# Table build moved to DMA and GPSIMD, three leading fills gathered straight from the inputs, statically unrolled gather stream, and a later first refill turn

A Trainium2 kernel in raw Bass, reviewed for correctness before it was run.

## The reference

~~~python
import numpy as np
import jax
import jax.numpy as jnp
def _softmax(x, axis=-1):
    return jax.nn.softmax(x, axis=axis)
def _gelu(x):
    return jax.nn.gelu(x, approximate=True)
def _silu(x):
    return jax.nn.silu(x)
def _sigmoid(x):
    return jax.nn.sigmoid(x)
def _layernorm(x, axis=-1, eps=1e-05):
    m = jnp.mean(x, axis=axis, keepdims=True)
    v = jnp.var(x, axis=axis, keepdims=True)
    return (x - m) / jnp.sqrt(v + eps)
def _scatter_add(tgt, idx, src, axis=0):
    return tgt.at[idx].add(src)
def _segment_sum(src, seg, n):
    return jax.ops.segment_sum(src, seg, n)
kernel_name = 'mk_rec_standalone_d1_rec_r8_4e0ca1'
def setup_inputs(seed: int=0):
    np.random.seed(seed)
    _w = jnp.asarray
    def _rec_inputs():
        import jax
        import jax.numpy as jnp
        _rk = jax.random.key(seed)
        r_x = jnp.stack([jax.random.randint(jax.random.fold_in(jax.random.fold_in(_rk, 1), 0), (2048,), 72, 99964, jnp.int32), jax.random.randint(jax.random.fold_in(jax.random.fold_in(_rk, 1), 1), (2048,), 78, 99917, jnp.int32), jax.random.randint(jax.random.fold_in(jax.random.fold_in(_rk, 1), 2), (2048,), 131, 99898, jnp.int32), jax.random.randint(jax.random.fold_in(jax.random.fold_in(_rk, 1), 3), (2048,), 78, 99862, jnp.int32), jax.random.randint(jax.random.fold_in(jax.random.fold_in(_rk, 1), 4), (2048,), 17, 99945, jnp.int32), jax.random.randint(jax.random.fold_in(jax.random.fold_in(_rk, 1), 5), (2048,), 152, 99949, jnp.int32), jax.random.randint(jax.random.fold_in(jax.random.fold_in(_rk, 1), 6), (2048,), 81, 99775, jnp.int32), jax.random.randint(jax.random.fold_in(jax.random.fold_in(_rk, 1), 7), (2048,), 79, 99885, jnp.int32), jax.random.randint(jax.random.fold_in(jax.random.fold_in(_rk, 1), 8), (2048,), 71, 99987, jnp.int32), jax.random.randint(jax.random.fold_in(jax.random.fold_in(_rk, 1), 9), (2048,), 29, 99954, jnp.int32), jax.random.randint(jax.random.fold_in(jax.random.fold_in(_rk, 1), 10), (2048,), 28, 99945, jnp.int32), jax.random.randint(jax.random.fold_in(jax.random.fold_in(_rk, 1), 11), (2048,), 55, 99939, jnp.int32), jax.random.randint(jax.random.fold_in(jax.random.fold_in(_rk, 1), 12), (2048,), 18, 99907, jnp.int32), jax.random.randint(jax.random.fold_in(jax.random.fold_in(_rk, 1), 13), (2048,), 3, 99946, jnp.int32), jax.random.randint(jax.random.fold_in(jax.random.fold_in(_rk, 1), 14), (2048,), 6, 99946, jnp.int32), jax.random.randint(jax.random.fold_in(jax.random.fold_in(_rk, 1), 15), (2048,), 190, 99935, jnp.int32), jax.random.randint(jax.random.fold_in(jax.random.fold_in(_rk, 1), 16), (2048,), 96, 99865, jnp.int32), jax.random.randint(jax.random.fold_in(jax.random.fold_in(_rk, 1), 17), (2048,), 20, 99964, jnp.int32), jax.random.randint(jax.random.fold_in(jax.random.fold_in(_rk, 1), 18), (2048,), 45, 99917, jnp.int32), jax.random.randint(jax.random.fold_in(jax.random.fold_in(_rk, 1), 19), (2048,), 32, 99942, jnp.int32), jax.random.randint(jax.random.fold_in(jax.random.fold_in(_rk, 1), 20), (2048,), 1, 99938, jnp.int32), jax.random.randint(jax.random.fold_in(jax.random.fold_in(_rk, 1), 21), (2048,), 5, 99978, jnp.int32), jax.random.randint(jax.random.fold_in(jax.random.fold_in(_rk, 1), 22), (2048,), 1, 12483, jnp.int32), jax.random.randint(jax.random.fold_in(jax.random.fold_in(_rk, 1), 23), (2048,), 131, 99973, jnp.int32), jax.random.randint(jax.random.fold_in(jax.random.fold_in(_rk, 1), 24), (2048,), 46, 99986, jnp.int32), jax.random.randint(jax.random.fold_in(jax.random.fold_in(_rk, 1), 25), (2048,), 11, 12488, jnp.int32), jax.random.randint(jax.random.fold_in(jax.random.fold_in(_rk, 1), 26), (2048,), 22, 99973, jnp.int32), jax.random.randint(jax.random.fold_in(jax.random.fold_in(_rk, 1), 27), (2048,), 33, 99714, jnp.int32), jax.random.randint(jax.random.fold_in(jax.random.fold_in(_rk, 1), 28), (2048,), 39, 99987, jnp.int32), jax.random.randint(jax.random.fold_in(jax.random.fold_in(_rk, 1), 29), (2048,), 97, 99990, jnp.int32), jax.random.randint(jax.random.fold_in(jax.random.fold_in(_rk, 1), 30), (2048,), 15, 99971, jnp.int32), jax.random.randint(jax.random.fold_in(jax.random.fold_in(_rk, 1), 31), (2048,), 14, 99990, jnp.int32)], axis=0)
        return r_x
    r_x = _rec_inputs()
    def _L0_rec_setup():
        import jax, jax.numpy as jnp
        import numpy as np
        F = 32
        B = 256
        K = 64
        H = 64
        VOCAB = 12500
        key = jax.random.key(seed)
        ks = jax.random.split(key, 7)
        x = jax.random.randint(ks[0], (F, B), 0, VOCAB)
        emb_v = jax.random.normal(ks[1], (VOCAB, K), jnp.float32) * 0.05
        at_w = jax.random.normal(ks[2], (K, H), jnp.float32) * 0.1
        at_b = jnp.zeros((H,), jnp.float32)
        at_h = jax.random.normal(ks[3], (H, 1), jnp.float32) * 0.1
        p = jax.random.normal(ks[4], (K, 1), jnp.float32) * 0.1
        w0 = jnp.zeros((), jnp.float32)
        w1 = jax.random.normal(ks[5], (VOCAB, 1), jnp.float32) * 0.05
        return {'x': x, 'emb_v': emb_v, 'at_w': at_w, 'at_b': at_b, 'at_h': at_h, 'p': p, 'w0': w0, 'w1': w1}
    _L0_rec_all = _L0_rec_setup()
    _L0_rec_in = {k: v for k, v in _L0_rec_all.items() if k in ('emb_v', 'at_w', 'at_b', 'at_h', 'p', 'w0', 'w1')}
    del _L0_rec_all
    return {'r_x': r_x, 'L0_rec_emb_v': _L0_rec_in['emb_v'], 'L0_rec_at_w': _L0_rec_in['at_w'], 'L0_rec_at_b': _L0_rec_in['at_b'], 'L0_rec_at_h': _L0_rec_in['at_h'], 'L0_rec_p': _L0_rec_in['p'], 'L0_rec_w0': _L0_rec_in['w0'], 'L0_rec_w1': _L0_rec_in['w1']}
def reference(r_x, L0_rec_emb_v, L0_rec_at_w, L0_rec_at_b, L0_rec_at_h, L0_rec_p, L0_rec_w0, L0_rec_w1):
    import jax
    import jax.numpy as jnp
    def _L0_rec_ref(x, emb_v, at_w, at_b, at_h, p, w0, w1):
        import jax, jax.numpy as jnp
        import numpy as np
        F = 32
        B = 256
        K = 64
        H = 64
        VOCAB = 12500
        V = emb_v[x]
        iu, ju = np.triu_indices(F, k=1)
        VV = V[iu] * V[ju]
        hid = jax.nn.relu(jnp.einsum('pbk,kh->pbh', VV, at_w) + at_b)
        score = jnp.einsum('pbh,ho->pbo', hid, at_h)
        pooled = jnp.sum(VV * score, axis=0)
        at_fm_score = pooled @ p
        fm1 = w0 + jnp.sum(w1[x], axis=0)
        logit = at_fm_score + fm1
        prob = jax.nn.sigmoid(logit)
        return prob
    y = _L0_rec_ref(r_x, L0_rec_emb_v, L0_rec_at_w, L0_rec_at_b, L0_rec_at_h, L0_rec_p, L0_rec_w0, L0_rec_w1)
    return y
_drawn_inputs = setup_inputs
def setup_inputs(seed=0):
    import zlib
    import numpy as np
    out = dict(_drawn_inputs(seed))
    spreads = {'L0_rec_at_b': (0.0, 0.8)}
    factors = {'L0_rec_emb_v': 5.784,
     'L0_rec_at_w': 8.0,
     'L0_rec_at_h': 8.0,
     'L0_rec_p': 7.795,
     'L0_rec_w1': 7.883}
    for name, (base, spread) in spreads.items():
        noise = np.random.default_rng([zlib.crc32(name.encode()), seed]).standard_normal(out[name].shape)
        drawn = base * np.exp(spread * noise) if base else spread * noise
        out[name] = jnp.asarray(drawn.astype(out[name].dtype))
    for name, factor in factors.items():
        out[name] = (out[name] * factor).astype(out[name].dtype)
    return out
~~~

## The kernel before

This version passed the check below.

~~~python
from contextlib import ExitStack
import concourse.bass as bass
from concourse import mybir
FIELDS, BATCH, EMB, HID, VOCAB = 32, 2048, 64, 64, 12500
QUARTERS = 4
NB = BATCH // QUARTERS
NM = NB // QUARTERS
FILL_M = 4
FILLS = NM // FILL_M
GROUP = FILL_M * QUARTERS
TILES = 2 * FILL_M
GATHERS = 2 * TILES
STEPS = FIELDS // 4
ROUNDS = 2 * STEPS
COLS = GROUP * FIELDS
ORDER = [(s, g) for s in range(STEPS) for g in range(2)]
FIRST_ORDER = [(s, g) for g in range(2) for s in range(STEPS // 2)] + ORDER[ROUNDS // 2:]
TURN_BEFORE = 8
SCORED_AFTER = {3: (-1, (6, 7)), 7: (0, (0, 1)), 11: (0, (2, 3)), 15: (0, (4, 5))}
LAST_STEPS = (6, 7)
X_SLOTS, H_SLOTS, Z_SLOTS = 4, 4, 3
ROW = EMB + 1
EMB_AT, W1_AT = (1, 0), (0, EMB)
JOINT = EMB + 2
RUN = 8
CHUNKS = VOCAB // (128 * RUN)
MAIN = 128 * RUN * CHUNKS
TAIL_RUN = 4
TAIL = (VOCAB - MAIN) // TAIL_RUN
HALF_CHUNKS = ((0, CHUNKS // 2), (CHUNKS // 2, CHUNKS))
def segments(s):
    n = FIELDS - 1 - 2 * s
    return [(s, FIELDS - n, n, 0), (STEPS * 2 - 1 - s, n, FIELDS - n, GROUP * n)]
def z_slot(r):
    return (r if r < TURN_BEFORE else r + 1) % Z_SLOTS
TURN_SLOT = TURN_BEFORE % Z_SLOTS
def z_before(r):
    if r == 2:
        return -3
    if r < 2:
        return r - 2
    return r - 2 if TURN_BEFORE <= r < TURN_BEFORE + 2 else r - 3
def afm_kernel(nc, r_x, emb_v, at_w, at_b, at_h, p, w0, w1, out):
    fp32, bf16 = mybir.dt.float32, mybir.dt.bfloat16
    int32, uint32 = mybir.dt.int32, mybir.dt.uint32
    ALU = mybir.AluOpType
    ACT = mybir.ActivationFunctionType
    AX = mybir.AxisListType
    table = nc.dram_tensor("table", (VOCAB, JOINT), fp32, kind="Internal").ap()
    ctx = ExitStack()
    with ctx:
        def sb(name, shape, dt=fp32):
            return ctx.enter_context(nc.sbuf_tensor(name, shape, dt))
        def ps(name, shape):
            return ctx.enter_context(nc.psum_tensor(name, shape, fp32))
        def sem(name):
            return ctx.enter_context(nc.semaphore(name))
        w_sb = sb("w_sb", [128, HID])
        bias = sb("bias", [128, 1])
        hcol = sb("hcol", [128, 1])
        pcol = sb("pcol", [128, 1])
        pmask = sb("pmask", [128, 2])
        w0_sb = sb("w0_sb", [QUARTERS, 1])
        ident = sb("ident", [128, 128])
        score_w = sb("score_w", [128, FIELDS // 2, FIELDS])
        zeros = sb("zeros", [128, COLS], bf16)
        upper = sb("upper", [128, FIELDS])
        jrow_i = sb("jrow_i", [128, FIELDS], int32)
        prow_i = sb("prow_i", [128, 1], int32)
        bits_i = sb("bits_i", [128, 4], int32)
        row_i = sb("row_i", [128, 1])
        row_q = sb("row_q", [128, 1])
        pick_Q = sb("pick_Q", [128, QUARTERS])
        pick = sb("pick", [128, QUARTERS, 2 * QUARTERS - 1])
        idx_raw = sb("idx_raw", [128, NB], int32)
        idx = sb("idx", [128, NB], uint32)
        joint_idx = sb("joint_idx", [128, NB], uint32)
        idx_stage = [sb(f"idx_stage{i}", [128, QUARTERS, FILL_M], uint32) for i in range(2)]
        raw = sb("raw", [128, CHUNKS, RUN, EMB])
        raw_w1 = sb("raw_w1", [128, CHUNKS, RUN])
        joined = sb("joined", [128, CHUNKS, RUN, JOINT])
        tail = sb("tail", [TAIL, TAIL_RUN, JOINT])
        tail_w1 = sb("tail_w1", [TAIL, TAIL_RUN])
        rows = [sb(f"rows{i}", [128, TILES, 2, ROW]) for i in range(2)]
        V = [sb(f"V{i}", [128, 2 * GROUP, FIELDS]) for i in range(2)]
        pV = sb("pV", [128, 2 * GROUP, 2, 2, FIELDS // 2])
        X = sb("X", [128, X_SLOTS, 2, 2 * COLS])
        H = sb("H", [128, H_SLOTS, 2, 2 * COLS])
        gram = [sb(f"gram{i}", [128, GROUP, FIELDS]) for i in range(2)]
        prod = sb("prod", [128, GROUP, FIELDS])
        idx_wrap, idx_sum = [z[:, :, :].rearrange("p b j -> p (b j)") for z in (gram[0], prod)]
        part = sb("part", [128, FILLS * GROUP])
        w1_all = sb("w1_all", [128, QUARTERS, NM])
        y_sb = sb("y_sb", [QUARTERS, QUARTERS, NM])
        warm = sb("warm", [QUARTERS, 1])
        Z = ps("Z", [128, Z_SLOTS, 2, COLS])
        SG = [ps(f"SG{i}", [128, GROUP, FIELDS]) for i in range(2)]
        logit = SG[0][0:QUARTERS, :, :].rearrange("a b j -> a (b j)")
        idx_loaded = sem("idx_loaded")
        idx_chain = sem("idx_chain")
        idx_ready = sem("idx_ready")
        idx_staged = sem("idx_staged")
        raw_loaded = [sem(f"raw_loaded{k}") for k in range(2)]
        tail_loaded = sem("tail_loaded")
        tail_joined = sem("tail_joined")
        rows_joined = [sem(f"rows_joined{k}") for k in range(2)]
        table_stored = sem("table_stored")
        small_loaded = sem("small_loaded")
        iotas_ready = sem("iotas_ready")
        mask_chain = sem("mask_chain")
        consts_ready = sem("consts_ready")
        pmask_ready = sem("pmask_ready")
        score_w_cleared = sem("score_w_cleared")
        ident_cleared = sem("ident_cleared")
        ident_ready = sem("ident_ready")
        w1_first = sem("w1_first")
        first_rows = [sem(f"first_rows{g}") for g in range(2)]
        first_turned = sem("first_turned")
        first_v = sem("first_v")
        second_rows = sem("second_rows")
        rows_gathered = [sem(f"rows_gathered{i}") for i in range(2)]
        rows_turned = sem("rows_turned")
        w1_kept = sem("w1_kept")
        v_ready = sem("v_ready")
        pv_ready = sem("pv_ready")
        x_ready = sem("x_ready")
        z_ready = sem("z_ready")
        hid_ready = sem("hid_ready")
        scored = sem("scored")
        gram_ready = sem("gram_ready")
        gram_masked = sem("gram_masked")
        prod_ready = sem("prod_ready")
        part_ready = sem("part_ready")
        sigmoid_loaded = sem("sigmoid_loaded")
        logit_ready = sem("logit_ready")
        y_ready = sem("y_ready")
        y_stored = sem("y_stored")
        block = ctx.enter_context(nc.Block())
        def over_fills(eng, fill):
            fill(0, 0, True, False)
            with eng.Fori(1, FILLS - 2, 2) as t:
                fill(t, 1, False, False)
                fill(t + 1, 0, False, False)
            fill(FILLS - 1, (FILLS - 1) % 2, False, True)
        def gathered(t, parity):
            return 16 * GATHERS // 2 * (t - parity)
        @block.sync
        def _(sp):
            for q in range(QUARTERS):
                sp.dma_start(idx_raw[q * FIELDS:(q + 1) * FIELDS, :],
                             r_x[:, q * NB:(q + 1) * NB]).then_inc(idx_loaded, 16)
            def chunks(dram, c0, c1):
                return dram[0:MAIN, :].rearrange("(c p r) k -> p c r k", p=128, r=RUN)[:, c0:c1, :, :]
            last_rows = [dram[MAIN:VOCAB, :].rearrange("(p r) k -> p r k", r=TAIL_RUN) for dram in (emb_v, table)]
            for k, (c0, c1) in enumerate(HALF_CHUNKS):
                sp.dma_start(raw[:, c0:c1, :, :], chunks(emb_v, c0, c1)).then_inc(raw_loaded[k], 16)
                sp.dma_start(raw_w1[:, c0:c1, :], w1[0:MAIN, :].rearrange("(c p r) o -> p c (r o)", p=128, r=RUN)[:, c0:c1, :]
                             ).then_inc(raw_loaded[k], 16)
            sp.dma_start(tail[:, :, 1:1 + EMB], last_rows[0]).then_inc(tail_loaded, 16)
            sp.dma_start(tail_w1[:, :], w1[MAIN:VOCAB, :].rearrange("(p r) o -> p (r o)", r=TAIL_RUN)).then_inc(tail_loaded, 16)
            for g in range(2):
                sp.wait_ge(first_rows[g], 16 * GATHERS // 2)
            for k, (c0, c1) in enumerate(HALF_CHUNKS):
                sp.wait_ge(rows_joined[k], 3)
                sp.dma_start(chunks(table, c0, c1), joined[:, c0:c1, :, :]).then_inc(table_stored, 16)
            sp.wait_ge(tail_loaded, 32)
            sp.wait_ge(tail_joined, 2)
            sp.dma_start(last_rows[1], tail[:, :, :]).then_inc(table_stored, 16)
            sp.wait_ge(y_ready, 1)
            sp.dma_start(out.rearrange("(q a m) o -> a q (m o)", q=QUARTERS, a=QUARTERS), y_sb[:, :, :]).then_inc(y_stored, 16)
            sp.wait_ge(y_stored, 16)
        @block.gpsimd
        def _(pool):
            nc.gpsimd.iota(prow_i[:, :], pattern=[[0, 1]], base=0, channel_multiplier=1)
            nc.gpsimd.iota(jrow_i[:, :], pattern=[[1, FIELDS]], base=0, channel_multiplier=0).then_inc(iotas_ready, 1)
            nc.gpsimd.memset(ident[:, :], 0.0).then_inc(ident_cleared, 1)
            pool.wait_ge(ident_cleared, 1)
            nc.gpsimd.affine_select(out=ident[:, :], in_=ident[:, :], compare_op=ALU.not_equal, fill=1.0, base=0,
                                    pattern=[[-1, 128]], channel_multiplier=1).then_inc(ident_ready, 1)
            flat = table.rearrange("v (k o) -> (v k) o", o=1)
            def gather(t, parity, source):
                stage = idx_stage[parity]
                joint = source is flat
                nc.gpsimd.tensor_copy(stage[:, :, :],
                                      (joint_idx if joint else idx)[:, :].rearrange("p (a m) -> p a m", a=QUARTERS)[:, :, bass.ds(t * FILL_M, FILL_M)]
                                      ).then_inc(idx_staged, 1)
                pool.wait_ge(idx_staged, t + 1)
                pool.nop(nofuse=True)
                for g in range(2):
                    for m in range(FILL_M):
                        for half in range(2):
                            at = bass.IndirectOffsetOnAxis(ap=stage[:, 2 * half + g, m:m + 1], axis=0)
                            c0, c1 = (0, ROW) if joint else (EMB_AT[half], EMB_AT[half] + EMB)
                            arrived = rows_gathered[parity] if joint else (first_rows[g], second_rows)[t]
                            pool.indirect_dma_start(out=rows[parity][:, g * FILL_M + m, half, c0:c1], out_offset=None,
                                                    in_=source, in_offset=at).then_inc(arrived, 16)
            def gather_w1(t):
                for Q in range(QUARTERS):
                    for n in range(t * FILL_M, (t + 1) * FILL_M):
                        at = bass.IndirectOffsetOnAxis(ap=idx[:, Q * NM + n:Q * NM + n + 1], axis=0)
                        pool.indirect_dma_start(out=w1_all[:, Q, n:n + 1], out_offset=None, in_=w1,
                                                in_offset=at).then_inc(w1_first, 16)
            def refill(t, parity):
                pool.wait_ge(rows_turned, t - 2)
                pool.wait_ge(w1_kept, 2 * (t - 3))
                gather(t, parity, flat)
            pool.wait_ge(idx_ready, 1)
            gather(0, 0, emb_v)
            pool.wait_ge(idx_ready, 2)
            gather(1, 1, emb_v)
            pool.wait_ge(first_turned, 2)
            pool.wait_ge(idx_ready, 4)
            pool.wait_ge(table_stored, 16 * 3)
            gather(2, 0, flat)
            pool.wait_ge(rows_turned, 1)
            gather(3, 1, flat)
            with pool.Fori(4, FILLS - 1, 2) as t:
                refill(t, 0)
                refill(t + 1, 1)
            gather_w1(0)
            gather_w1(1)
        @block.vector
        def _(dve):
            dve.wait_ge(idx_loaded, 16 * QUARTERS)
            for k, (m0, m1) in enumerate(((0, FILL_M), (FILL_M, NM))):
                raws, wrap, total, ok = [z[:, :].rearrange("p (a m) -> p a m", a=QUARTERS)[:, :, m0:m1]
                                         for z in (idx_raw, idx_wrap, idx_sum, idx)]
                nc.vector.tensor_scalar(wrap, raws, 0.0, float(VOCAB), ALU.is_lt, ALU.mult).then_inc(idx_chain, 1)
                dve.wait_ge(idx_chain, 2 * k + 1)
                nc.vector.tensor_tensor(total, raws, wrap, ALU.add).then_inc(idx_chain, 1)
                dve.wait_ge(idx_chain, 2 * k + 2)
                nc.vector.tensor_scalar(ok, total, 0.0, float(VOCAB - 1), ALU.max, ALU.min).then_inc(idx_ready, 1)
            dve.wait_ge(idx_ready, 2)
            for half in range(2):
                cols = slice(half * 2 * NM, (half + 1) * 2 * NM)
                nc.vector.tensor_scalar(joint_idx[:, cols], idx[:, cols], float(JOINT), float(half), ALU.mult, ALU.add
                                        ).then_inc(idx_ready, 1)
            nc.vector.memset(zeros[:, :], 0.0)
            nc.vector.memset(score_w[:, :, :], 0.0).then_inc(score_w_cleared, 1)
            nc.vector.memset(pick[:, :, :], 0.0).then_inc(mask_chain, 1)
            dve.wait_ge(iotas_ready, 1)
            dve.wait_ge(mask_chain, 1)
            for Q in range(QUARTERS):
                nc.vector.memset(pick[32 * Q:32 * Q + 32, Q, QUARTERS - 1:QUARTERS], 1.0)
            nc.vector.tensor_scalar(bits_i[:, 0:1], prow_i[:, :], 15, 1, ALU.bitwise_and, ALU.logical_shift_left)
            nc.vector.tensor_scalar(bits_i[:, 1:2], prow_i[:, :], 4, 1, ALU.logical_shift_right, ALU.bitwise_and)
            nc.vector.tensor_scalar(bits_i[:, 2:3], prow_i[:, :], 4, 2, ALU.logical_shift_right, ALU.bitwise_and)
            nc.vector.tensor_scalar(bits_i[:, 3:4], prow_i[:, :], 6, None, ALU.logical_shift_right).then_inc(mask_chain, 1)
            dve.wait_ge(mask_chain, 2)
            nc.vector.tensor_tensor(row_i[:, :], bits_i[:, 0:1], bits_i[:, 1:2], ALU.add)
            nc.vector.tensor_tensor(row_q[:, :], bits_i[:, 2:3], bits_i[:, 3:4], ALU.add).then_inc(mask_chain, 1)
            dve.wait_ge(mask_chain, 3)
            nc.vector.tensor_scalar(upper[:, :], jrow_i[:, :], row_i[:, :], None, ALU.is_gt)
            nc.vector.tensor_scalar(pick_Q[:, :], jrow_i[:, 0:QUARTERS], row_q[:, :], None, ALU.is_equal).then_inc(mask_chain, 1)
            nc.vector.memset(pmask[:, :], 0.0).then_inc(mask_chain, 1)
            dve.wait_ge(small_loaded, 16 * 9)
            dve.wait_ge(score_w_cleared, 1)
            for half in range(2):
                rng = slice(64 * half, 64 * half + 64)
                for slot in range(FIELDS // 2):
                    c = half * (FIELDS // 2) + slot
                    last = nc.vector.tensor_copy(score_w[rng, slot, c:c + 1], hcol[rng, :])
            last.then_inc(consts_ready, 1)
            dve.wait_ge(mask_chain, 5)
            for half in range(2):
                rng = slice(64 * half, 64 * half + 64)
                last = nc.vector.tensor_copy(pmask[rng, half:half + 1], pcol[rng, :])
            last.then_inc(pmask_ready, 1)
            def mask_gram(t, parity):
                dve.wait_ge(gram_ready, t + 1)
                shape = [128, GROUP, FIELDS - 1]
                nc.vector.tensor_tensor(gram[parity][:, :, 1:FIELDS], SG[parity][:, :, 1:FIELDS],
                                        upper[:, 1:FIELDS].unsqueeze(1).to_broadcast(shape), ALU.mult
                                        ).then_inc(gram_masked, 1)
            def weigh(t, parity):
                dve.wait_ge(gram_masked, t + 1)
                dve.wait_ge(scored, STEPS * (t + 1))
                nc.vector.tensor_tensor(prod[:, :, 1:FIELDS], SG[parity][:, :, 1:FIELDS], gram[parity][:, :, 1:FIELDS],
                                        ALU.mult).then_inc(prod_ready, 1)
            def sum_pairs(t):
                dve.wait_ge(prod_ready, t + 1)
                nc.vector.tensor_reduce(part[:, bass.ds(t * GROUP, GROUP)], prod[:, :, 1:FIELDS], AX.X, ALU.add
                                        ).then_inc(part_ready, 1)
            def join(k):
                c0, c1 = HALF_CHUNKS[k]
                dve.wait_ge(raw_loaded[k], 32)
                for c in (0, 1 + EMB):
                    nc.vector.tensor_copy(joined[:, c0:c1, :, c], raw_w1[:, c0:c1, :]).then_inc(rows_joined[k], 1)
                nc.vector.tensor_copy(joined[:, c0:c1, :, 1:1 + EMB], raw[:, c0:c1, :, :]).then_inc(rows_joined[k], 1)
            def products(t, parity, first, last):
                if not first:
                    dve.wait_ge(v_ready, t)
                for r, (s, g) in enumerate(FIRST_ORDER if first else ORDER):
                    if first and r in (0, STEPS // 2):
                        dve.wait_ge(first_v, g + 1)
                    if r == 8:
                        mask_gram(t, parity)
                    if r == 10 and not first:
                        weigh(t - 1, 1 - parity)
                    if r == 12 and not first:
                        sum_pairs(t - 1)
                    if not first:
                        dve.wait_ge(z_ready, ROUNDS * t + r - 2 * X_SLOTS + 1)
                    elif s >= X_SLOTS:
                        dve.wait_ge(z_ready, FIRST_ORDER.index((s - X_SLOTS, g)) + 1)
                    for slot, j0, nj, c0 in segments(s):
                        shape = [128, 2, GROUP, nj]
                        b0, x0 = g * GROUP, g * COLS + c0
                        vj = V[parity][:, b0:b0 + GROUP, j0:FIELDS].unsqueeze(1).to_broadcast(shape)
                        vi = V[parity][:, b0:b0 + GROUP, 2 * slot:2 * slot + 2].rearrange("p b c -> p c b")
                        xo = X[:, s % X_SLOTS, :, x0:x0 + GROUP * nj].rearrange("p c (b j) -> p c b j", j=nj)
                        last_one = nc.vector.tensor_tensor(xo, vj, vi.unsqueeze(3).to_broadcast(shape), ALU.mult)
                    last_one.then_inc(x_ready, 1)
            join(0)
            over_fills(dve, products)
            weigh(FILLS - 1, (FILLS - 1) % 2)
            sum_pairs(FILLS - 1)
        @block.scalar
        def _(act):
            def keep_v(t, parity, slot, first):
                act.wait_ge(rows_turned, t)
                if not first:
                    act.wait_ge(x_ready, ROUNDS * (t - 1))
                    act.wait_ge(gram_ready, t - 1)
                nc.scalar.copy(V[parity][:, :, :], Z[:, slot, :, :].rearrange("p g (b f) -> p (g b) f", f=FIELDS)
                               ).then_inc(v_ready, 1)
            def keep_pv(t, parity, half):
                if isinstance(t, int) and t == 0:
                    act.wait_ge(first_v, 2)
                    act.wait_ge(pmask_ready, 1)
                else:
                    act.wait_ge(v_ready, t)
                    act.wait_ge(gram_ready, t)
                nc.scalar.activation(pV[:, :, half, :, :], V[parity][:, :, :].rearrange("p b (i c) -> p b c i", c=2),
                                     ACT.Copy, scale=pmask[:, half:half + 1]).then_inc(pv_ready, 1)
            def join(k):
                c0, c1 = HALF_CHUNKS[k]
                act.wait_ge(raw_loaded[k], 32)
                for c in (0, 1 + EMB):
                    nc.scalar.copy(joined[:, c0:c1, :, c], raw_w1[:, c0:c1, :]).then_inc(rows_joined[k], 1)
                nc.scalar.copy(joined[:, c0:c1, :, 1:1 + EMB], raw[:, c0:c1, :, :]).then_inc(rows_joined[k], 1)
            def keep_w1(t, parity):
                for half in range(2):
                    src = rows[parity][:, :, half, W1_AT[half]].rearrange("p (g m) -> p g m", g=2)
                    nc.scalar.copy(w1_all[:, 2 * half:2 * half + 2, bass.ds(t * FILL_M, FILL_M)], src
                                   ).then_inc(w1_kept, 1)
            for half in range(2):
                lo, hi = half * 64, half * 64 + 64
                nc.scalar.dma_start(pcol[lo:hi, :], p).then_inc(small_loaded, 16)
                nc.scalar.dma_start(bias[lo:hi, :], at_b.rearrange("(h o) -> h o", o=1)).then_inc(small_loaded, 16)
                nc.scalar.dma_start(hcol[lo:hi, :], at_h).then_inc(small_loaded, 16)
            nc.scalar.dma_start(w0_sb[:, :], w0.to_broadcast([QUARTERS, 1])).then_inc(small_loaded, 16)
            for half in range(2):
                nc.scalar.dma_start(w_sb[64 * half:64 * half + 64, :], at_w).then_inc(small_loaded, 16)
            act.wait_ge(small_loaded, 16 * 9)
            nc.scalar.activation(warm[:, :], w0_sb[:, :], ACT.Sigmoid).then_inc(sigmoid_loaded, 1)
            def first_keep_v(g):
                act.wait_ge(first_turned, g + 1)
                nc.scalar.copy(V[0][:, g * GROUP:(g + 1) * GROUP, :], SG[1][:, :, :]).then_inc(first_v, 1)
            join(1)
            act.wait_ge(tail_loaded, 32)
            for c in (0, 1 + EMB):
                nc.scalar.copy(tail[:, :, c], tail_w1[:, :]).then_inc(tail_joined, 1)
            first_keep_v(0)
            def relus(t, parity, first, last):
                for r in range(ROUNDS):
                    if not last:
                        if r == 8:
                            keep_v(t + 1, 1 - parity, TURN_SLOT, first)
                        if r == 10:
                            keep_pv(t + 1, 1 - parity, 0)
                        if r == 12 and not first:
                            keep_w1(t + 1, 1 - parity)
                        if r == 14:
                            keep_pv(t + 1, 1 - parity, 1)
                    if first and r == STEPS // 2:
                        first_keep_v(1)
                        for half in range(2):
                            keep_pv(0, 0, half)
                    act.wait_ge(z_ready, ROUNDS * t + r + 1)
                    s, g = (FIRST_ORDER if first else ORDER)[r]
                    if g == 0 and (not first or s >= H_SLOTS):
                        act.wait_ge(scored, STEPS * t + s - H_SLOTS + 1)
                    nc.scalar.activation(H[:, s % H_SLOTS, :, COLS * g:COLS * g + COLS], Z[:, z_slot(r), :, :], ACT.Relu,
                                         bias=bias[:, 0:1]).then_inc(hid_ready, 1)
            over_fills(act, relus)
            act.wait_ge(logit_ready, 1)
            nc.scalar.activation(y_sb[:, :, :].rearrange("a q m -> a m q"), logit.rearrange("a (m q) -> a m q", q=QUARTERS),
                                 ACT.Sigmoid, bias=w0_sb[:, 0:1]).then_inc(y_ready, 1)
        @block.tensor
        def _(pe):
            def turn(t, parity):
                if isinstance(t, int) and t == 1:
                    pe.wait_ge(second_rows, 16 * GATHERS)
                else:
                    pe.wait_ge(rows_gathered[parity], gathered(t, parity))
                embs = rows[parity][:, :, :, :].rearrange("p t h k -> p t (h k)")
                for g in range(2):
                    for m in range(FILL_M):
                        last = nc.tensor.transpose(Z[:, TURN_SLOT, g, 128 * m:128 * m + 128],
                                                   embs[:, g * FILL_M + m, 1:1 + 2 * EMB], ident[:, :])
                last.then_inc(rows_turned, 1)
            def first_turn(g):
                pe.wait_ge(first_rows[g], 16 * GATHERS // 2)
                if g == 1:
                    pe.wait_ge(first_v, 1)
                embs = rows[0][:, :, :, :].rearrange("p t h k -> p t (h k)")
                banked = SG[1][:, :, :].rearrange("p b f -> p (b f)")
                for m in range(FILL_M):
                    last = nc.tensor.transpose(banked[:, 128 * m:128 * m + 128],
                                               embs[:, g * FILL_M + m, 1:1 + 2 * EMB], ident[:, :])
                last.then_inc(first_turned, 1)
            def keep_busy(n):
                for _ in range(n):
                    nc.tensor.matmul(SG[0][0:32, :, :], zeros[:, 0:32], zeros[:, :].rearrange("p (b j) -> p b j", j=FIELDS),
                                     start=True, stop=True)
            def hidden(t, r, first, last):
                pe.wait_ge(x_ready, ROUNDS * t + r + 1)
                if r == TURN_BEFORE + 2 and not last:
                    pe.wait_ge(v_ready, t + 1)
                elif not first or r >= Z_SLOTS:
                    pe.wait_ge(hid_ready, ROUNDS * t + z_before(r) + 1)
                pe.nop(nofuse=True)
                s, g = (FIRST_ORDER if first else ORDER)[r]
                for half in range(2):
                    k = slice(64 * half, 64 * half + 64)
                    for par in range(2):
                        done = nc.tensor.matmul(Z[64 * par:64 * par + 64, z_slot(r), half, :], w_sb[k, :],
                                                X[k, s % X_SLOTS, par, COLS * g:COLS * g + COLS], start=True, stop=True)
                done.then_inc(z_ready, 1)
            def scores(t, parity, s):
                order = FIRST_ORDER if isinstance(t, int) and t == 0 else ORDER
                pe.wait_ge(hid_ready, ROUNDS * t + order.index((s, 1)) + 1)
                if s == 0:
                    pe.wait_ge(gram_masked, t + 1)
                for slot, j0, nj, c0 in segments(s):
                    for g in range(2):
                        for half in range(2):
                            at = 32 * (2 * g + half)
                            hid = H[:, s % H_SLOTS, half, g * COLS + c0:g * COLS + c0 + GROUP * nj]
                            last = nc.tensor.matmul(SG[parity][at:at + 32, :, j0:FIELDS], score_w[:, slot, :],
                                                    hid.rearrange("p (b j) -> p b j", j=nj),
                                                    start=(s == 0 and c0 == 0), stop=(s == STEPS - 1 and c0 > 0),
                                                    skip_group_check=True)
                last.then_inc(scored, 1)
            def grams(t, parity):
                pe.wait_ge(pv_ready, 2 * t + 2)
                if not (isinstance(t, int) and t <= 1):
                    pe.wait_ge(prod_ready, t - 1)
                for b in range(GROUP):
                    for g in range(2):
                        for half in range(2):
                            at = 32 * (2 * g + half)
                            last = nc.tensor.matmul(SG[parity][at:at + 32, b, :],
                                                    pV[:, g * GROUP + b, half, :, :].rearrange("p c i -> p (c i)"),
                                                    V[parity][:, g * GROUP + b, :], start=(b == 0), stop=(b == GROUP - 1),
                                                    skip_group_check=True)
                last.then_inc(gram_ready, 1)
            pe.wait_ge(ident_ready, 1)
            pe.wait_ge(consts_ready, 1)
            pe.wait_ge(small_loaded, 16 * 9)
            first_turn(0)
            keep_busy(8)
            def products(t, parity, first, last):
                for r in range(ROUNDS):
                    if r == TURN_BEFORE and not last:
                        pe.wait_ge(hid_ready, ROUNDS * t + TURN_BEFORE - Z_SLOTS + 1)
                        turn(t + 1, 1 - parity)
                    hidden(t, r, first, last)
                    if first and r == 3:
                        first_turn(1)
                    if first and r == 5:
                        grams(0, 0)
                    if r in SCORED_AFTER:
                        back, steps = SCORED_AFTER[r]
                        for s in steps:
                            if back == 0:
                                scores(t, parity, s)
                            elif not first:
                                scores(t - 1, 1 - parity, s)
                    if r == ROUNDS - 1 and not last:
                        grams(t + 1, 1 - parity)
            def linear_term():
                pe.wait_ge(prod_ready, FILLS - 1)
                pe.wait_ge(w1_first, 2 * 16 * GATHERS)
                pe.wait_ge(w1_kept, 2 * (FILLS - 2))
                by_q = logit.rearrange("a (m q) -> a q m", q=QUARTERS)
                for q in range(QUARTERS):
                    for Q in range(QUARTERS):
                        nc.tensor.matmul(by_q[:, q, :], pick[:, q, QUARTERS - 1 - Q:2 * QUARTERS - 1 - Q],
                                         w1_all[:, Q, :], start=(q == 0 and Q == 0), stop=False,
                                         skip_group_check=True)
            over_fills(pe, products)
            linear_term()
            for s in LAST_STEPS:
                scores(FILLS - 1, (FILLS - 1) % 2, s)
            for done, c0, c1 in ((FILLS - 1, 0, GROUP * (FILLS - 1)), (FILLS, GROUP * (FILLS - 1), GROUP * FILLS)):
                pe.wait_ge(part_ready, done)
                last = nc.tensor.matmul(logit[:, c0:c1], pick_Q[:, :], part[:, c0:c1],
                                        start=False, stop=True, skip_group_check=True)
            last.then_inc(logit_ready, 1)
_INS = ["r_x", "L0_rec_emb_v", "L0_rec_at_w", "L0_rec_at_b", "L0_rec_at_h", "L0_rec_p", "L0_rec_w0", "L0_rec_w1"]
def kernel(**inputs):
    import numpy as _np
    import concourse.bacc as _bacc
    from concourse import mybir as _mybir
    from concourse.bass_utils import run_bass_kernel_spmd as _run
    nc = _bacc.Bacc("TRN2", target_bir_lowering=False, num_devices=1)
    arrays, args = {}, []
    for name in _INS:
        a = _np.ascontiguousarray(inputs[name])
        if a.ndim == 0:
            a = a.reshape(1, 1)
        arrays[f"in_{name}_dram"] = a
        args.append(nc.dram_tensor(f"in_{name}_dram", a.shape, _mybir.dt.from_np(a.dtype), kind="ExternalInput").ap())
    out = nc.dram_tensor("out_dram", (BATCH, 1), _mybir.dt.float32, kind="ExternalOutput").ap()
    afm_kernel(nc, *args, out)
    r = _run(nc, [arrays], core_ids=[0])
    return r.results[0]["out_dram"]
~~~

## The change

The joint table (w1, embedding, w1) is now assembled without VectorE and ScalarE: embedding chunks are loaded by DMA directly into `joined` and `tail`, and GPSIMD writes only the two w1 columns. Fills 0 to 2 gather plain embeddings from `emb_v`, so the table is needed only from fill 3, and their w1 values are gathered separately, one column after each later refill and the rest in a final call. GPSIMD's loop is unrolled so that gathers index `idx` and `joint_idx` directly without a staging copy. The transpose and copy for fill 1 move to the end of fill 0, so the first products do not wait for the second set of rows.

~~~diff
--- before.py
+++ after.py
@@ -1,4 +1,5 @@
+import itertools
 from contextlib import ExitStack
 import concourse.bass as bass
 from concourse import mybir
 FIELDS, BATCH, EMB, HID, VOCAB = 32, 2048, 64, 64, 12500
@@ -26,8 +27,9 @@
 CHUNKS = VOCAB // (128 * RUN)
 MAIN = 128 * RUN * CHUNKS
 TAIL_RUN = 4
 TAIL = (VOCAB - MAIN) // TAIL_RUN
+PLAIN_FILLS = 3
 HALF_CHUNKS = ((0, CHUNKS // 2), (CHUNKS // 2, CHUNKS))
 def segments(s):
     n = FIELDS - 1 - 2 * s
     return [(s, FIELDS - n, n, 0), (STEPS * 2 - 1 - s, n, FIELDS - n, GROUP * n)]
@@ -74,10 +76,8 @@
         pick = sb("pick", [128, QUARTERS, 2 * QUARTERS - 1])
         idx_raw = sb("idx_raw", [128, NB], int32)
         idx = sb("idx", [128, NB], uint32)
         joint_idx = sb("joint_idx", [128, NB], uint32)
-        idx_stage = [sb(f"idx_stage{i}", [128, QUARTERS, FILL_M], uint32) for i in range(2)]
-        raw = sb("raw", [128, CHUNKS, RUN, EMB])
         raw_w1 = sb("raw_w1", [128, CHUNKS, RUN])
         joined = sb("joined", [128, CHUNKS, RUN, JOINT])
         tail = sb("tail", [TAIL, TAIL_RUN, JOINT])
         tail_w1 = sb("tail_w1", [TAIL, TAIL_RUN])
@@ -98,13 +98,13 @@
         logit = SG[0][0:QUARTERS, :, :].rearrange("a b j -> a (b j)")
         idx_loaded = sem("idx_loaded")
         idx_chain = sem("idx_chain")
         idx_ready = sem("idx_ready")
-        idx_staged = sem("idx_staged")
-        raw_loaded = [sem(f"raw_loaded{k}") for k in range(2)]
+        w1_loaded = sem("w1_loaded")
+        joined_loaded = [sem(f"joined_loaded{k}") for k in range(2)]
         tail_loaded = sem("tail_loaded")
-        tail_joined = sem("tail_joined")
-        rows_joined = [sem(f"rows_joined{k}") for k in range(2)]
+        w1_joined = sem("w1_joined")
+        w1_cleared = sem("w1_cleared")
         table_stored = sem("table_stored")
         small_loaded = sem("small_loaded")
         iotas_ready = sem("iotas_ready")
         mask_chain = sem("mask_chain")
@@ -151,22 +151,22 @@
                              r_x[:, q * NB:(q + 1) * NB]).then_inc(idx_loaded, 16)
             def chunks(dram, c0, c1):
                 return dram[0:MAIN, :].rearrange("(c p r) k -> p c r k", p=128, r=RUN)[:, c0:c1, :, :]
             last_rows = [dram[MAIN:VOCAB, :].rearrange("(p r) k -> p r k", r=TAIL_RUN) for dram in (emb_v, table)]
-            for k, (c0, c1) in enumerate(HALF_CHUNKS):
-                sp.dma_start(raw[:, c0:c1, :, :], chunks(emb_v, c0, c1)).then_inc(raw_loaded[k], 16)
-                sp.dma_start(raw_w1[:, c0:c1, :], w1[0:MAIN, :].rearrange("(c p r) o -> p c (r o)", p=128, r=RUN)[:, c0:c1, :]
-                             ).then_inc(raw_loaded[k], 16)
-            sp.dma_start(tail[:, :, 1:1 + EMB], last_rows[0]).then_inc(tail_loaded, 16)
-            sp.dma_start(tail_w1[:, :], w1[MAIN:VOCAB, :].rearrange("(p r) o -> p (r o)", r=TAIL_RUN)).then_inc(tail_loaded, 16)
+            sp.dma_start(raw_w1[:, :, :], w1[0:MAIN, :].rearrange("(c p r) o -> p c (r o)", p=128, r=RUN)).then_inc(w1_loaded, 16)
+            sp.dma_start(tail_w1[:, :], w1[MAIN:VOCAB, :].rearrange("(p r) o -> p (r o)", r=TAIL_RUN)).then_inc(w1_loaded, 16)
             for g in range(2):
                 sp.wait_ge(first_rows[g], 16 * GATHERS // 2)
+            sp.dma_start(tail[:, :, 1:1 + EMB], last_rows[0]).then_inc(tail_loaded, 16)
             for k, (c0, c1) in enumerate(HALF_CHUNKS):
-                sp.wait_ge(rows_joined[k], 3)
+                for c in range(c0, c1):
+                    sp.dma_start(joined[:, c, :, 1:1 + EMB], chunks(emb_v, c, c + 1)[:, 0, :, :]).then_inc(joined_loaded[k], 16)
+            sp.wait_ge(w1_joined, 4)
+            sp.wait_ge(tail_loaded, 16)
+            sp.dma_start(last_rows[1], tail[:, :, :]).then_inc(table_stored, 16)
+            for k, (c0, c1) in enumerate(HALF_CHUNKS):
+                sp.wait_ge(joined_loaded[k], 16 * (c1 - c0))
                 sp.dma_start(chunks(table, c0, c1), joined[:, c0:c1, :, :]).then_inc(table_stored, 16)
-            sp.wait_ge(tail_loaded, 32)
-            sp.wait_ge(tail_joined, 2)
-            sp.dma_start(last_rows[1], tail[:, :, :]).then_inc(table_stored, 16)
             sp.wait_ge(y_ready, 1)
             sp.dma_start(out.rearrange("(q a m) o -> a q (m o)", q=QUARTERS, a=QUARTERS), y_sb[:, :, :]).then_inc(y_stored, 16)
             sp.wait_ge(y_stored, 16)
         @block.gpsimd
@@ -177,49 +177,49 @@
             pool.wait_ge(ident_cleared, 1)
             nc.gpsimd.affine_select(out=ident[:, :], in_=ident[:, :], compare_op=ALU.not_equal, fill=1.0, base=0,
                                     pattern=[[-1, 128]], channel_multiplier=1).then_inc(ident_ready, 1)
             flat = table.rearrange("v (k o) -> (v k) o", o=1)
-            def gather(t, parity, source):
-                stage = idx_stage[parity]
-                joint = source is flat
-                nc.gpsimd.tensor_copy(stage[:, :, :],
-                                      (joint_idx if joint else idx)[:, :].rearrange("p (a m) -> p a m", a=QUARTERS)[:, :, bass.ds(t * FILL_M, FILL_M)]
-                                      ).then_inc(idx_staged, 1)
-                pool.wait_ge(idx_staged, t + 1)
-                pool.nop(nofuse=True)
+            def gather(t):
+                joint = t >= PLAIN_FILLS
+                source, at_rows = (flat, joint_idx) if joint else (emb_v, idx)
                 for g in range(2):
                     for m in range(FILL_M):
                         for half in range(2):
-                            at = bass.IndirectOffsetOnAxis(ap=stage[:, 2 * half + g, m:m + 1], axis=0)
+                            col = (2 * half + g) * NM + t * FILL_M + m
                             c0, c1 = (0, ROW) if joint else (EMB_AT[half], EMB_AT[half] + EMB)
-                            arrived = rows_gathered[parity] if joint else (first_rows[g], second_rows)[t]
-                            pool.indirect_dma_start(out=rows[parity][:, g * FILL_M + m, half, c0:c1], out_offset=None,
-                                                    in_=source, in_offset=at).then_inc(arrived, 16)
-            def gather_w1(t):
-                for Q in range(QUARTERS):
-                    for n in range(t * FILL_M, (t + 1) * FILL_M):
-                        at = bass.IndirectOffsetOnAxis(ap=idx[:, Q * NM + n:Q * NM + n + 1], axis=0)
-                        pool.indirect_dma_start(out=w1_all[:, Q, n:n + 1], out_offset=None, in_=w1,
-                                                in_offset=at).then_inc(w1_first, 16)
-            def refill(t, parity):
+                            arrived = first_rows[g] if t == 0 else second_rows if t == 1 else rows_gathered[t % 2]
+                            pool.indirect_dma_start(out=rows[t % 2][:, g * FILL_M + m, half, c0:c1], out_offset=None,
+                                                    in_=source,
+                                                    in_offset=bass.IndirectOffsetOnAxis(ap=at_rows[:, col:col + 1], axis=0)
+                                                    ).then_inc(arrived, 16)
+            plain_w1 = iter([(Q, n) for n in range(PLAIN_FILLS * FILL_M) for Q in range(QUARTERS)])
+            def gather_w1(k):
+                for Q, n in itertools.islice(plain_w1, k):
+                    at = bass.IndirectOffsetOnAxis(ap=idx[:, Q * NM + n:Q * NM + n + 1], axis=0)
+                    pool.indirect_dma_start(out=w1_all[:, Q, n:n + 1], out_offset=None, in_=w1,
+                                            in_offset=at).then_inc(w1_first, 16)
+            for half in range(2):
+                nc.gpsimd.memset(rows[0][:, :, half, W1_AT[half]], 0.0).then_inc(w1_cleared, 1)
+            pool.wait_ge(idx_ready, 1)
+            gather(0)
+            pool.wait_ge(w1_loaded, 32)
+            for c in (0, 1 + EMB):
+                nc.gpsimd.tensor_copy(joined[:, :, :, c], raw_w1[:, :, :]).then_inc(w1_joined, 1)
+                nc.gpsimd.tensor_copy(tail[:, :, c], tail_w1[:, :]).then_inc(w1_joined, 1)
+            pool.wait_ge(idx_ready, 2)
+            gather(1)
+            pool.wait_ge(first_turned, 2)
+            gather(2)
+            pool.wait_ge(rows_turned, 1)
+            pool.wait_ge(idx_ready, 4)
+            pool.wait_ge(table_stored, 16 * 3)
+            gather(3)
+            for t in range(4, FILLS):
                 pool.wait_ge(rows_turned, t - 2)
                 pool.wait_ge(w1_kept, 2 * (t - 3))
-                gather(t, parity, flat)
-            pool.wait_ge(idx_ready, 1)
-            gather(0, 0, emb_v)
-            pool.wait_ge(idx_ready, 2)
-            gather(1, 1, emb_v)
-            pool.wait_ge(first_turned, 2)
-            pool.wait_ge(idx_ready, 4)
-            pool.wait_ge(table_stored, 16 * 3)
-            gather(2, 0, flat)
-            pool.wait_ge(rows_turned, 1)
-            gather(3, 1, flat)
-            with pool.Fori(4, FILLS - 1, 2) as t:
-                refill(t, 0)
-                refill(t + 1, 1)
-            gather_w1(0)
-            gather_w1(1)
+                gather(t)
+                gather_w1(1)
+            gather_w1(PLAIN_FILLS * GATHERS)
         @block.vector
         def _(dve):
             dve.wait_ge(idx_loaded, 16 * QUARTERS)
             for k, (m0, m1) in enumerate(((0, FILL_M), (FILL_M, NM))):
@@ -280,14 +280,8 @@
             def sum_pairs(t):
                 dve.wait_ge(prod_ready, t + 1)
                 nc.vector.tensor_reduce(part[:, bass.ds(t * GROUP, GROUP)], prod[:, :, 1:FIELDS], AX.X, ALU.add
                                         ).then_inc(part_ready, 1)
-            def join(k):
-                c0, c1 = HALF_CHUNKS[k]
-                dve.wait_ge(raw_loaded[k], 32)
-                for c in (0, 1 + EMB):
-                    nc.vector.tensor_copy(joined[:, c0:c1, :, c], raw_w1[:, c0:c1, :]).then_inc(rows_joined[k], 1)
-                nc.vector.tensor_copy(joined[:, c0:c1, :, 1:1 + EMB], raw[:, c0:c1, :, :]).then_inc(rows_joined[k], 1)
             def products(t, parity, first, last):
                 if not first:
                     dve.wait_ge(v_ready, t)
                 for r, (s, g) in enumerate(FIRST_ORDER if first else ORDER):
@@ -310,20 +304,19 @@
                         vi = V[parity][:, b0:b0 + GROUP, 2 * slot:2 * slot + 2].rearrange("p b c -> p c b")
                         xo = X[:, s % X_SLOTS, :, x0:x0 + GROUP * nj].rearrange("p c (b j) -> p c b j", j=nj)
                         last_one = nc.vector.tensor_tensor(xo, vj, vi.unsqueeze(3).to_broadcast(shape), ALU.mult)
                     last_one.then_inc(x_ready, 1)
-            join(0)
             over_fills(dve, products)
             weigh(FILLS - 1, (FILLS - 1) % 2)
             sum_pairs(FILLS - 1)
         @block.scalar
         def _(act):
-            def keep_v(t, parity, slot, first):
+            def keep_v(t, parity):
                 act.wait_ge(rows_turned, t)
-                if not first:
+                if not (isinstance(t, int) and t == 1):
                     act.wait_ge(x_ready, ROUNDS * (t - 1))
                     act.wait_ge(gram_ready, t - 1)
-                nc.scalar.copy(V[parity][:, :, :], Z[:, slot, :, :].rearrange("p g (b f) -> p (g b) f", f=FIELDS)
+                nc.scalar.copy(V[parity][:, :, :], Z[:, TURN_SLOT, :, :].rearrange("p g (b f) -> p (g b) f", f=FIELDS)
                                ).then_inc(v_ready, 1)
             def keep_pv(t, parity, half):
                 if isinstance(t, int) and t == 0:
                     act.wait_ge(first_v, 2)
@@ -332,14 +325,8 @@
                     act.wait_ge(v_ready, t)
                     act.wait_ge(gram_ready, t)
                 nc.scalar.activation(pV[:, :, half, :, :], V[parity][:, :, :].rearrange("p b (i c) -> p b c i", c=2),
                                      ACT.Copy, scale=pmask[:, half:half + 1]).then_inc(pv_ready, 1)
-            def join(k):
-                c0, c1 = HALF_CHUNKS[k]
-                act.wait_ge(raw_loaded[k], 32)
-                for c in (0, 1 + EMB):
-                    nc.scalar.copy(joined[:, c0:c1, :, c], raw_w1[:, c0:c1, :]).then_inc(rows_joined[k], 1)
-                nc.scalar.copy(joined[:, c0:c1, :, 1:1 + EMB], raw[:, c0:c1, :, :]).then_inc(rows_joined[k], 1)
             def keep_w1(t, parity):
                 for half in range(2):
                     src = rows[parity][:, :, half, W1_AT[half]].rearrange("p (g m) -> p g m", g=2)
                     nc.scalar.copy(w1_all[:, 2 * half:2 * half + 2, bass.ds(t * FILL_M, FILL_M)], src
@@ -352,25 +339,22 @@
             nc.scalar.dma_start(w0_sb[:, :], w0.to_broadcast([QUARTERS, 1])).then_inc(small_loaded, 16)
             for half in range(2):
                 nc.scalar.dma_start(w_sb[64 * half:64 * half + 64, :], at_w).then_inc(small_loaded, 16)
             act.wait_ge(small_loaded, 16 * 9)
+            act.wait_ge(w1_cleared, 2)
             nc.scalar.activation(warm[:, :], w0_sb[:, :], ACT.Sigmoid).then_inc(sigmoid_loaded, 1)
             def first_keep_v(g):
                 act.wait_ge(first_turned, g + 1)
                 nc.scalar.copy(V[0][:, g * GROUP:(g + 1) * GROUP, :], SG[1][:, :, :]).then_inc(first_v, 1)
-            join(1)
-            act.wait_ge(tail_loaded, 32)
-            for c in (0, 1 + EMB):
-                nc.scalar.copy(tail[:, :, c], tail_w1[:, :]).then_inc(tail_joined, 1)
             first_keep_v(0)
             def relus(t, parity, first, last):
                 for r in range(ROUNDS):
-                    if not last:
+                    if not last and not first:
                         if r == 8:
-                            keep_v(t + 1, 1 - parity, TURN_SLOT, first)
+                            keep_v(t + 1, 1 - parity)
                         if r == 10:
                             keep_pv(t + 1, 1 - parity, 0)
-                        if r == 12 and not first:
+                        if r == 12:
                             keep_w1(t + 1, 1 - parity)
                         if r == 14:
                             keep_pv(t + 1, 1 - parity, 1)
                     if first and r == STEPS // 2:
@@ -382,8 +366,12 @@
                     if g == 0 and (not first or s >= H_SLOTS):
                         act.wait_ge(scored, STEPS * t + s - H_SLOTS + 1)
                     nc.scalar.activation(H[:, s % H_SLOTS, :, COLS * g:COLS * g + COLS], Z[:, z_slot(r), :, :], ACT.Relu,
                                          bias=bias[:, 0:1]).then_inc(hid_ready, 1)
+                if first:
+                    keep_v(1, 1)
+                    for half in range(2):
+                        keep_pv(1, 1, half)
             over_fills(act, relus)
             act.wait_ge(logit_ready, 1)
             nc.scalar.activation(y_sb[:, :, :].rearrange("a q m -> a m q"), logit.rearrange("a (m q) -> a m q", q=QUARTERS),
                                  ACT.Sigmoid, bias=w0_sb[:, 0:1]).then_inc(y_ready, 1)
@@ -415,9 +403,9 @@
                     nc.tensor.matmul(SG[0][0:32, :, :], zeros[:, 0:32], zeros[:, :].rearrange("p (b j) -> p b j", j=FIELDS),
                                      start=True, stop=True)
             def hidden(t, r, first, last):
                 pe.wait_ge(x_ready, ROUNDS * t + r + 1)
-                if r == TURN_BEFORE + 2 and not last:
+                if r == TURN_BEFORE + 2 and not first and not last:
                     pe.wait_ge(v_ready, t + 1)
                 elif not first or r >= Z_SLOTS:
                     pe.wait_ge(hid_ready, ROUNDS * t + z_before(r) + 1)
                 pe.nop(nofuse=True)
@@ -462,16 +450,19 @@
             first_turn(0)
             keep_busy(8)
             def products(t, parity, first, last):
                 for r in range(ROUNDS):
-                    if r == TURN_BEFORE and not last:
+                    if r == TURN_BEFORE and not first and not last:
                         pe.wait_ge(hid_ready, ROUNDS * t + TURN_BEFORE - Z_SLOTS + 1)
                         turn(t + 1, 1 - parity)
                     hidden(t, r, first, last)
                     if first and r == 3:
                         first_turn(1)
                     if first and r == 5:
                         grams(0, 0)
+                    if first and r == ROUNDS - 1:
+                        pe.wait_ge(hid_ready, ROUNDS - 2)
+                        turn(1, 1)
                     if r in SCORED_AFTER:
                         back, steps = SCORED_AFTER[r]
                         for s in steps:
                             if back == 0:
@@ -481,9 +472,9 @@
                     if r == ROUNDS - 1 and not last:
                         grams(t + 1, 1 - parity)
             def linear_term():
                 pe.wait_ge(prod_ready, FILLS - 1)
-                pe.wait_ge(w1_first, 2 * 16 * GATHERS)
+                pe.wait_ge(w1_first, PLAIN_FILLS * 16 * GATHERS)
                 pe.wait_ge(w1_kept, 2 * (FILLS - 2))
                 by_q = logit.rearrange("a (m q) -> a q m", q=QUARTERS)
                 for q in range(QUARTERS):
                     for Q in range(QUARTERS):
~~~

## The check

The check is the build for the chip, then a run in the instruction-level simulator with its race detector on. The run must end, and the outputs must be finite and agree with the reference within bounds. The ways it can end:

A. it passes
B. a data race: two accesses to the same memory (SBUF, PSUM or DRAM) that nothing orders, a PSUM bank conflict among them
C. a semaphore race: a wait that different increments can meet, or an increment or clear that is not ordered with a wait and can change what the wait sees
D. deadlock or hang: instructions wait on each other for ever, whether the build finds the cycle, the simulator stops, or the run times out
E. NaN or inf turns up in an output or on the way
F. wrong values: finite, but they differ from the reference by more than the check allows
G. a read of memory that was never written or still holds another tile's data, or an access out of bounds
H. the build refuses the kernel: no space, an operand or instruction that the hardware rules do not allow, or a check of the builder such as low-precision accumulation
I. the chip stops the program with an error

## The review, before the run

**Z slot 2 around the moved turn (least trusted place).** In fill 0, slot 2 is used by rounds 2, 5, 10 and 13. `turn(1, 1)` now follows `hidden` of round 15, behind `pe.wait_ge(hid_ready, ROUNDS - 2)`. That is 14, so the relu of round 13 has read the slot.
- Round 10 of fill 0 now takes the `elif` and waits `hid_ready` ≥ 8. Round 5, the last user of its slot, is covered. Rounds 8 and 9 wait for 7 and 8, which cover rounds 6 and 7.
- Fill 1 round 2 rewrites slot 2. Its own wait (`z_before(2) = -3`, value 14) does not cover `keep_v(1, 1)`.
- The order comes through `x_ready` ≥ 19. DVE produces that only after `dve.wait_ge(v_ready, t)` with t = 1, and `keep_v` increments `v_ready` after reading the slot. This is safe, but only transitively.

**Deadlock at the end of fill 0.** PE runs `hidden(15)`, the turn, scores 4 and 5, then `grams(1, 1)`.
- Relu 14 needs `scored` ≥ 4, which is met after round 11. Relu 13 needs no more than that, so `hid_ready` 14 arrives.
- ACT then runs `keep_v(1, 1)` on `rows_turned` 1, and `keep_pv` on `gram_ready` 1, given at round 5. `pv_ready` reaches 4 and releases `grams(1, 1)`.
- Fill 1 relu 0 needs `scored` ≥ 5, which PE gives before the grams. There is no cycle.

**SG[1].** `grams(1, 1)` waits for `pv_ready` 4, which follows `first_keep_v(1)` on ACT. The turned data has been read.

**Rows buffers.** `gather(2)` waits `first_turned` 2, `gather(3)` waits `rows_turned` 1, and `gather(t)` waits `rows_turned` ≥ t−2 and `w1_kept` ≥ 2(t−3).
- Keeps start at fill 2 with two increments each, so 2(t−3) is exactly fill t−2.
- Fill counts are 128 per `first_rows`, 256 in `second_rows` and 256 per later fill. `gathered(2, 0)` is 256, and each parity's next gather is issued only after its turn.

**Unwritten w1 columns.** Fill 2 is plain, yet `keep_w1(2)` still reads columns 0 and 64 of `rows[0]`. GPSIMD zeroes them and ACT waits `w1_cleared` 2. The plain gathers write columns 1–64 and 0–63 and never touch those bytes. `gather(4)` overwrites them only after `w1_kept` 2, which also orders it after the memset. `gather(3)` writes all of `rows[1]` before its first keep.

**w1_all columns 8 to 11.** These are written by `keep_w1(2)` (zeros) and then by the w1 gathers. The first w1 gather comes after the t = 4 wait on `w1_kept` ≥ 2, so the true values land last. The iterator holds 48 pairs; 28 are consumed in the loop and 20 by the final call. `w1_first` reaches 768 = `PLAIN_FILLS * 16 * GATHERS`. `w1_kept` reaches 60 as awaited.

**Table.** `w1_loaded` is 32, `w1_joined` is 4, each `joined_loaded` is 6·16 = 96, `tail_loaded` is 16 and `table_stored` is 48. Every wait is for the full total. DMA into columns 1–64 and GPSIMD into columns 0 and 65 are unordered but disjoint. The earlier version already had interleaved strided accesses without order: DVE finishing `idx` beside the staging read of it. Disjoint strides were therefore accepted.

**Indices.** `idx` and `joint_idx` are read under `idx_ready` 1, 2 and 4. Column `(2 * half + g) * NM + t * FILL_M + m` matches the old staged view. The largest joint index, 824,935, is below 2^24 and exact. A `[128, 1]` slice as offset was already used by `gather_w1`.

**Build.** SBUF use falls by `raw` and the stages. No removed name is still referenced, and the call sites of `keep_v` match its new signature. The removed `pool.nop(nofuse=True)` leaves waits directly before indirect DMAs. The sequencer evaluates waits before dispatch, so order is kept; this form was not exercised before.

**Numerics.** The arithmetic is unchanged.

Chances: A 86, B 5, C 2, D 2, E 1, F 1, G 1, H 2, I 0.

Forecast: A.

## The result

The version passed the check.

## An earlier try

An earlier version of this change failed with a data race:

~~~text
RaceCondition: Single-core race (core 0)
READ(rows0) without proper synchronization with prior op WRITE(rows0) which is Pool instruction #10, but this READ is only synchronized with Pool instructions through #9.
Prior Instruction I-92 :  PL Memset out=[dt.float32@rows0_set:[[1040, 128], [130, 8]]] mode=Const constant=0  update:S[w1_cleared]++1
Current Instruction I-2371 : ACT TensorCopy out=[dt.float32@w1_all_set:R[Activation_tmp_2376][[512, 128], [128, 2], [1, 4]]] in=[dt.float32@rows0_set:[[1040, 128], [130, 8]]]  update:S[w1_kept]++1
~~~

From that version to this one:

~~~diff
--- before.py
+++ after.py
@@ -340,6 +340,7 @@
             for half in range(2):
                 nc.scalar.dma_start(w_sb[64 * half:64 * half + 64, :], at_w).then_inc(small_loaded, 16)
             act.wait_ge(small_loaded, 16 * 9)
+            act.wait_ge(w1_cleared, 2)
             nc.scalar.activation(warm[:, :], w0_sb[:, :], ACT.Sigmoid).then_inc(sigmoid_loaded, 1)
             def first_keep_v(g):
                 act.wait_ge(first_turned, g + 1)
~~~

## Why

**The zeroed w1 columns of `rows[0]` (an earlier try decides this).** Fill 2 is gathered plain, so no gather fills its w1 columns, yet `keep_w1(2, 0)` still copies them into `w1_all`. GPSIMD clears them with `nc.gpsimd.memset(rows[0][:, :, half, W1_AT[half]], 0.0).then_inc(w1_cleared, 1)`.

The earlier version had both memsets and increments, but no engine waited on `w1_cleared`. It failed with a race between a Pool memset of `rows0` and an ACT copy from `rows0` into `w1_all`. The only line added since is `act.wait_ge(w1_cleared, 2)`, and this version passes.

A long path already led from Pool to that read. The memsets precede `gather(2)` in Pool's code, PE's turn waits for that gather's rows, and `keep_v` waits on `rows_turned`. The detector did not accept the path as order: the read was "only synchronized with Pool instructions through #9". This fits the Trainium skill's page "PSUM — Partial Sum Buffer": there a trailing nop's increment waits only for earlier engine instructions to be dispatched, not completed. A later DMA from the same queue likewise need not show that the memset has finished.

The wait sits early on ACT and holds for every later ACT instruction. Two memsets increment, so a wait for 1 would have left one memset open (not run). `rows[1]` needs no clearing: its plain fill 1 has no `keep_w1`, and `gather(3)` writes whole rows.

**The true w1 values of fill 2.** The keep writes zeros to columns 8 to 11 of `w1_all`. Their gathers are pairs 32 to 47 of the iterator. The loop consumes 28 pairs, so these all fall in the final call, after `pool.wait_ge(w1_kept, 2 * (t - 3))` has been met at t = 31 with 56. `linear_term` waits for 768 on `w1_first`, which is 48 gathers of 16. The old total of 512 would have let it start with some of them outstanding (not run).

**The later first turn.** Fill 0 uses Z slot 2 in rounds 2, 5, 10 and 13. `pe.wait_ge(hid_ready, ROUNDS - 2)` is 14, so relu 13 has read the slot. Round 2 of fill 1 rewrites it after `x_ready` 19, which DVE gives only after `v_ready` 1, hence after `keep_v(1, 1)`.

The condition `not first` in `hidden` also matters. Without it, PE would wait at round 10 for `v_ready` 1. `keep_v(1, 1)` gives that only after `turn(1, 1)`, which PE's code reaches after round 15, so PE would hang (not run).

**The table.** SP waits for `w1_joined` 4, `tail_loaded` 16 and 96 on each `joined_loaded`. Pool waits for 48 on `table_stored` before `gather(3)`. All are full totals.

**Not settled.** The race message prints no start offset and no trip, so it does not say directly which memset it names. Only the `w1_cleared` wait was tested by leaving it out; the other places rest on reading the code.

## On a chip

The DMAs write 256-byte runs into `joined` and `tail` while GPSIMD may be writing the adjacent w1 words, and nothing orders the two. The Trainium skill's page "DMA: Bandwidth & Descriptors" says transfers below 512 B make the SDMA do a read-modify-write, without saying whether neighbouring bytes are touched. The simulator pass leaves that open, and no chip run is shown.

## The review in hindsight

The forecast was right. The step that decided it is "GPSIMD zeroes them and ACT waits `w1_cleared` 2": the earlier try shows that without this wait the version fails with a race between a memset of these columns and an ACT copy. The review saw that a plain fill 2 still meets `keep_w1(2)` and looked for the semaphore between memset and copy. It did not lean on Pool's program order.

It placed its least trust in Z slot 2, where its count was also correct. It did not say why the `w1_cleared` wait is needed although a path through `gather(2)`, the turn and `rows_turned` already exists; that path is what the detector refused.

One step is looser than the code. For columns 8 to 11 it relied on "The first w1 gather comes after the t = 4 wait". Those columns are gathered only in the final call, after a `w1_kept` wait for 56. The conclusion is the same.

## What to carry to other kernels

When a fill stops writing part of a buffer, find every reader of that part and what now initialises it. Then order the initialising write before the reader, for example with its own semaphore and a wait on the reader's engine: a later DMA from the same queue that reaches the reader did not count as order here. When a first trip is rescheduled, recheck each wait that assumed the old place, since a wait left ahead of the moved work can block the engine that must do it.
